# A change to a kernel

A Trainium2 kernel in raw Bass. Each change is traced through the code before it is run; then its result is given, and at the end why.

## The inputs

The reference program's inputs, by name, type and shape:

~~~text
L0_attn_a_x: float32 [4, 512, 512]
L0_attn_a_Wq: float32 [512, 512]
L0_attn_a_Wk: float32 [512, 128]
L0_attn_a_Wv: float32 [512, 128]
L0_attn_a_Wo: float32 [512, 512]
L0_attn_b_Wq: float32 [512, 512]
L0_attn_b_bq: float32 [512]
L0_attn_b_Wk: float32 [512, 512]
L0_attn_b_bk: float32 [512]
L0_attn_b_Wv: float32 [512, 512]
L0_attn_b_bv: float32 [512]
L0_attn_b_Wo: float32 [512, 512]
L0_attn_b_bo: float32 [512]
L0_ffn_gate_q: int32 [1376, 512]
L0_ffn_gate_scale: float32 [1376]
L0_ffn_gate_A: float32 [512, 32]
L0_ffn_gate_B: float32 [32, 1376]
L0_ffn_up_q: int32 [1376, 512]
L0_ffn_up_scale: float32 [1376]
L0_ffn_up_A: float32 [512, 32]
L0_ffn_up_B: float32 [32, 1376]
L0_ffn_down_q: int32 [512, 1376]
L0_ffn_down_scale: float32 [512]
L0_ffn_down_A: float32 [1376, 32]
L0_ffn_down_B: float32 [32, 512]
~~~

## The kernel

This version passes the check below. Parts that the changes do not touch are left out, as marked.

~~~python
from contextlib import ExitStack
import numpy as np
import concourse.bass as bass
from concourse import mybir
F32 = mybir.dt.float32
F32R = mybir.dt.float32r
BF16 = mybir.dt.bfloat16
F16 = mybir.dt.float16
I32 = mybir.dt.int32
ALU = mybir.AluOpType
ACT = mybir.ActivationFunctionType
AX_X = mybir.AxisListType.X
P = 128
BATCH, T, D = 4, 512, 512
NT = T // P
KD = D // P
HEADS, HD = 32, 16
# ... lines 18 to 25 left out
STK = PARTS * HD
MAXROW = STK
ROWS = STK + 3
VW = HD + 1
# ... lines 30 to 35 left out
    def __init__(self, sem, per_batch, credit=0):
        self.sem, self.per_batch, self.credit = sem, per_batch, credit
    def at(self, b, k):
        return b * self.per_batch + (k + self.credit)
class Phase:
# ... lines 41 to 47 left out
    def __exit__(self, *failed):
        if failed[0] is None:
# ... lines 50 to 55 left out
class Ring:
    def __init__(self, ctx, phase, nc, name, uses, slots, columns, slot_of=None, early=None):
        self.slots = slots
        self.psum = ctx.enter_context(nc.psum_tensor(f"{name}_ring", [P, slots, columns], F32))
        slot_of = slot_of or {u: i % slots for i, u in enumerate(uses)}
# ... lines 61 to 72 left out
    def give_credits(self, eng):
        for s in range(self.slots):
            eng.sem_inc(self.freed[s].sem, 1)
# ... lines 76 to 108 left out
class Norm:
    def __init__(self, ctx, phase, nc, name, identf, x_dram):
        sb = lambda n, s, d: ctx.enter_context(nc.sbuf_tensor(f"{name}_{n}", s, d))
        sem = lambda n: phase.semaphore(f"{name}_{n}")
        self.ring = Ring(ctx, phase, nc, f"{name}_norm", [f"X{t}" for t in range(NT)], 2, D)
# ... lines 114 to 116 left out
        self.xt = sb("xt", [P, 2, KD, T], F32R)
# ... lines 118 to 127 left out
        self.rstd_made = Signal(sem("rstd_made"), NT)
# ... lines 129 to 136 left out
    def statistics(self, dve, b, t):
# ... lines 138 to 140 left out
        dve.sem_inc(self.stats_seen, 1)
# ... lines 142 to 145 left out
    def root(self, pool, b, t):
        pool.wait_ge(self.var_made.sem, self.var_made.at(b, t + 1))
        pool.tensor_tensor(self.rstd[:, t:t + 1], self.var[:, t:t + 1], self.power[:], ALU.pow)\
            .then_inc(self.rstd_made.sem, 1)
    def normalise(self, dve, b, t):
        dve.wait_ge(self.rstd_made.sem, self.rstd_made.at(b, t + 1))
        if t >= 2:
            self.ring.read(dve, b, f"X{t - 2}")
        dve.tensor_scalar(self.xn[:, t % 2, :], self.x[:, t, :], self.mv[:, t, 0:1],
                          self.rstd[:, t:t + 1], ALU.subtract, ALU.mult).then_inc(self.normed.sem, 1)
    def transpose(self, pe, b, t):
        out = self.ring.take(pe, b, f"X{t}")
        pe.wait_ge(self.normed.sem, self.normed.at(b, t + 1))
        for f in range(KD):
            mm = pe.transpose(out[:, f * P:(f + 1) * P], self.xn[:, t % 2, f * P:(f + 1) * P],
                              self.identf[:])
        mm.then_inc(self.ring.is_filled(f"X{t}"), 1)
    def split_hi(self, act, b, t):
        src = self.ring.read(act, b, f"X{t}").rearrange("p (f t) -> p f t", f=KD)
        act.copy(self.xt[:, 0, :, t * P:(t + 1) * P], src).then_inc(self.hi_made.sem, 1)
    def split_lo(self, dve, b, t):
        src = self.ring.read(dve, b, f"X{t}").rearrange("p (f t) -> p f t", f=KD)
        dve.wait_ge(self.hi_made.sem, self.hi_made.at(b, t + 1))
        tok = slice(t * P, (t + 1) * P)
        dve.tensor_tensor(self.xt[:, 1, :, tok], src, self.xt[:, 0, :, tok].bitcast(F32), ALU.subtract)\
           .then_inc(self.ring.is_free(f"X{t}"), 1)
def passes(pe, out, pairs, start=True, stop=True):
    for i, (w, x) in enumerate(pairs):
        mm = pe.matmul(out, w, x, start=start and i == 0, stop=stop and i == len(pairs) - 1)
    return mm
class Timetable:
    SUB = 5
    def __init__(self, units, plan, head, n_parts):
# ... lines 179 to 183 left out
        pure = max(head) + n_parts + 2
        self.head = ([None] * pure + line(0, 0, self.cut), dict(head))
        self.head[1].update({pure + j: [(k, bb, u, t) for k, bb, u, t in plan.get(j, []) if bb == 0]
# ... lines 187 to 189 left out
        for pos, (b, s, i) in enumerate(body):
# ... lines 191 to 195 left out
        last[n + 3] = [("C", 0, 0, KD - 1)]
# ... lines 197 to 201 left out
        for pos in range(len(region[0])):
# ... lines 203 to 205 left out
    def turned(self, region, pos, lag=0):
# ... lines 207 to 211 left out
class Banks:
    def __init__(self, phase, name, psum, n, table):
# ... lines 214 to 216 left out
        before = [0] * n
        for key, region, times in (("head", table.head, 1), ("body", table.body, BATCH - 1),
                                   ("tail", table.tail, 1)):
            names = table.names(region)
            per = [len(range(i, len(names), n)) for i in range(n)]
            self.base[key] = (list(before), per)
            self.places[key] = {u: (i % n, i // n) for i, u in enumerate(names)}
# ... lines 224 to 240 left out
    def all_emptied(self, eng, where, uses, take=None):
        skip = None if take is None else self.places[where[0]][take][0]
# ... lines 243 to 250 left out
def attention(nc, phase, name, consts, x_dram, y_dram, w_dram, kv_heads, units, plan, head,
              rope_dram=None, bias_dram=None, biassel_dram=None):
    identf, identb, mask_qk = consts
    rope, biased = rope_dram is not None, bias_dram is not None
    rep = HEADS // kv_heads
    HU, KU = HEADS // units, kv_heads // units
    NQ, NKV = HU * HD, KU * HD
# ... lines 258 to 260 left out
    NST = HU + KU
    TPARTS = -(-NST // 8)
# ... lines 263 to 266 left out
    XB = NT if rope else 2
    VHEADS = 4
    GROUPS = KU // VHEADS
    VSLOTS = 2 if rope else 5
    MAXIMA, TASKS = 3, 2
    table = Timetable(units, plan, head, TPARTS)
    HI, LO = 0, 1
    SLOT_HI, SLOT_MID, Q_LO, K_LO = 2, 3, 5, 1
    with ExitStack() as ctx:
        sb = lambda n, s, d: ctx.enter_context(nc.sbuf_tensor(f"{name}_{n}", s, d))
        sem = lambda n: phase.semaphore(f"{name}_{n}")
# ... lines 278 to 280 left out
        banks = Banks(phase, name, ctx.enter_context(nc.psum_tensor(f"{name}_tasks", [P, TASKS, 512], F32)),
                      TASKS, table)
        x = sb("x", [P, XB, D], F32)
        res = sb("res", [P, 2, D], F32)
        xt = sb("xt", [P, 2, KD, T], F32R)
        ct = sb("ct", [P, 2, KD, T], F32R)
        cx = sb("ctx", [P, 2, NT, P], F32)
        w = sb("w", [P, 2, KD, WN], F32R)
        stacks = sb("stacks", [ROWS, 2, NST, T], BF16)
        v = sb("v", [P, VSLOTS, NT, VHEADS, VW], F32)
        staged = sb("staged", [P, NT, NST, PARTS, HD], BF16)
# ... lines 292 to 302 left out
        region = sb("region", [P, 2 * 2 * SUB * EW], F32)
        probs = region[:].rearrange("p (q i n) -> p q i n", q=2, i=2 * SUB)
        wraw = region[:, 0:KD * WN].rearrange("p (f n) -> p f n", f=KD)
        if rope:
            trig = sb("trig", [P, NT, 2, HD], F32)
            turned = sb("turned", [P, 2, NQ + NKV], F32)
        if biased:
            biasraw, biashi = (region[:, KD * WN + i * D:KD * WN + (i + 1) * D] for i in range(2))
            selraw = region[:, KD * WN + 2 * D:KD * WN + 2 * D + (units + 1) * P + 1]
# ... lines 312 to 314 left out
        w_loaded = [sem(f"w{f}_loaded") for f in range(KD)]
        w_hi_made, w_lo_made = sem("w_hi_made"), sem("w_lo_made")
        extra_loaded, extra_hi, extra_made = sem("extra_loaded"), sem("extra_hi"), sem("extra_made")
        ones_set, bias_cleared, av_cleared = sem("ones_set"), sem("bias_cleared"), sem("av_cleared")
# ... lines 319 to 326 left out
        rstd_made = Signal(sem("rstd_made"), NT)
# ... lines 328 to 337 left out
        waited = sem("pool_waited")
        cut_off = Signal(sem("cut_off"), SUB * PAIRS)
        nmax_chain = Signal(sem("nmax_chain"), 3 * PAIRS)
        nmax_split = Signal(sem("nmax_split"), PAIRS, 1)
        CHUNKS = SUB * PAIRS // 2
        scores_filled = [Signal(sem(f"scores{i}_filled"), CHUNKS) for i in range(2)]
        scores_freed = [Signal(sem(f"scores{i}_freed"), CHUNKS, 1) for i in range(2)]
        MB = 6 // MAXIMA
        maxima_filled = [Signal(sem(f"maxima{i}_filled"), MB * PAIRS) for i in range(MAXIMA)]
        maxima_freed = [Signal(sem(f"maxima{i}_freed"), MB * PAIRS, 1) for i in range(MAXIMA)]
        av_made = Signal(sem("av_made"), QUADS, 4)
        av_copied = Signal(sem("av_copied"), QUADS, 1)
        rows_filled = Signal(sem("rows_filled"), PAIRS, 1)
        rows_made = Signal(sem("rows_made"), PAIRS)
        rden_made = Signal(sem("rden_made"), QUADS)
        def head_at(kind):
            return [pos for pos, tasks in head.items() if any(x[0] == kind for x in tasks)]
        def split_cols(ap):
            return ap.rearrange("p (h d) -> p h d", d=HD)
        def unit(s):
            return s // STEPS
        def v_slot(b, u, g):
            return (b * units * GROUPS + u * GROUPS + g) % VSLOTS
        def heads(s, i):
            h = 2 * (s % STEPS) + i
            return h, HU + h // rep, h // rep
        def stack_out(copy, eng, where, u, t, p):
            n = min(8, NST - 8 * p)
            src = banks.read(eng, where, ("T", u, t, p)).bitcast(BF16)[0:STK, 0:n * P]
            copy(stacks[0:STK, u % 2, 8 * p:8 * p + n, t * P:(t + 1) * P],
                 src.rearrange("p (h t) -> p h t", t=P)).then_inc(banks.is_free(where, ("T", u, t, p)), 1)
        if rope:
            MAXIMA_AT = ((2, (0,)), (2, (1,)), (2, (2,)), (2, (3,)), (2, (4, 5)))
# ... lines 371 to 377 stand in the diff
            if s + ahead < PAIRS:
                return b, s + ahead
            return (b + 1, s + ahead - PAIRS) if region is table.body else None
        def preceding(region, b, s, back):
            if s >= back:
                return b, s - back
            return (b - 1, s - back + PAIRS) if region is table.body else None
        def x_ahead(region):
            return (5, 4, 2) if rope and region is not table.head else (3, 2, 1)
        block = ctx.enter_context(nc.Block())
        def whole(eng, part):
            part(table.head, ("head", 0), 0)
            for b in range(BATCH - 1):
                part(table.body, ("body", b), b)
            part(table.tail, ("tail", 0), BATCH - 1)
        @block.sync
        def _(sp):
            for i in range(2):
                sp.sem_inc(stored[i].sem, 16)
            def load(b, t):
                sp.wait_ge(xhi_made.sem, xhi_made.at(b, t + 1 - XB))
                sp.dma_start(x[:, t % XB, :], x_dram[b, t]).then_inc(x_loaded[t].sem, 16)
            for t in range(XB):
                load(0, t)
            sp.dma_start(wraw[:, :, 0:NU], w_dram[:, :, 0:NU]).then_inc(first_w_loaded, 16)
            if rope:
                sp.dma_start(trig[:].rearrange("p t a d -> p (t a d)"), rope_dram).then_inc(extra_loaded, 16)
            if biased:
                sp.wait_ge(bias_cleared, 1)
                sp.dma_start(biasraw[0:2 * (units + 1), :], bias_dram).then_inc(extra_loaded, 16)
                sp.dma_start(selraw, biassel_dram).then_inc(extra_loaded, 16)
            def other_weights(fs):
                for f in fs:
                    sp.dma_start(wraw[:, f, NU:WN], w_dram[:, f, NU:WN]).then_inc(w_loaded[f], 16)
            other_weights((0, 1))
            for t in range(XB, NT):
                load(0, t)
            other_weights((2, 3))
            for t in range(NT - XB):
                load(1, t)
            def next_tokens(b, more):
                for t in range(NT - XB, NT):
                    load(b + 1, t)
                if more:
                    for t in range(NT - XB):
                        load(b + 2, t)
            def residual(where, b):
                def load(t):
                    sp.wait_ge(stored[t % 2].sem, stored[t % 2].at(b, 16 * (t // 2)))
                    sp.dma_start(res[:, t % 2, :], x_dram[b, t]).then_inc(res_loaded[t % 2].sem, 16)
                load(0)
                load(1)
                for t in range(NT):
                    banks.emptied(sp, where, ("O", 0, t, 0))
                    sp.dma_start(y_dram[b, t], res[:, t % 2, :]).then_inc(stored[t % 2].sem, 16)
                    if t + 2 < NT:
                        load(t + 2)
            for b in range(BATCH - 2):
                next_tokens(b, True)
                residual(("body", b), b)
            next_tokens(BATCH - 2, False)
            residual(("body", BATCH - 2), BATCH - 2)
            residual(("tail", 0), BATCH - 1)
            for i in range(2):
# ... lines 442 to 451 stand in the diff
                pool.wait_ge(rows_filled.sem, rows_filled.at(b, s - 1))
                pool.sem_inc(waited, 1)
                pool.tensor_copy(np_[:, :, :, 0], nm).then_inc(nmax_chain.sem, 1)
                pool.wait_ge(nmax_chain.sem, nmax_chain.at(b, 3 * s + 1))
                pool.tensor_tensor(nr, nm, np_[:, :, :, 0], ALU.subtract).then_inc(nmax_chain.sem, 1)
                pool.wait_ge(nmax_chain.sem, nmax_chain.at(b, 3 * s + 2))
                pool.sem_inc(waited, 1)
                pool.tensor_copy(np_[:, :, :, 1], nr).then_inc(nmax_chain.sem, 1)
                pool.wait_ge(nmax_chain.sem, nmax_chain.at(b, 3 * s + 3))
                pool.tensor_tensor(np_[:, :, :, 2], nr, np_[:, :, :, 1], ALU.subtract)\
                    .then_inc(nmax_split.sem, 1)
            def causal(b, s, i):
                sbk, nth = (SUB * s + i) % 2, (SUB * s + i) // 2
                chunk = probs[:, s // 2 % 2, SUB * (s % 2) + i, :]
                pool.wait_ge(scores_freed[sbk].sem, scores_freed[sbk].at(b, nth + 1))
                pool.sem_inc(waited, 1)
                for at in ((0,), (0,), (0, 384), (0, 384), (0, 256))[i]:
                    last = pool.affine_select(out=chunk[:, at:at + P], in_=chunk[:, at:at + P],
                                              compare_op=ALU.is_ge, fill=0.0, base=0, pattern=[[1, P]],
                                              channel_multiplier=-1)
                last.then_inc(cut_off.sem, 1)
            def replicate(b, u, t):
                k = u * NT + t
                st = staged[:, t]
                hi, mid = st[:, :, SLOT_HI:SLOT_HI + 1, :], st[:, :, SLOT_MID, :]
                pool.tensor_copy(st[:, 0:HU, 0:2, :], hi[:, 0:HU].broadcast_to([P, HU, 2, HD]))
                pool.tensor_copy(st[:, 0:HU, 4, :], mid[:, 0:HU])
                pool.tensor_copy(st[:, HU:NST, 4:6, :], hi[:, HU:NST].broadcast_to([P, KU, 2, HD]))
                pool.tensor_copy(st[:, HU:NST, 0, :], mid[:, HU:NST]).then_inc(replicated.sem, 1)
            def part(region, where, b0):
                for pos, step in enumerate(region[0]):
                    for _, bb, _, t in table.started(region, pos + x_ahead(region)[1], 0, "X"):
# ... lines 484 to 489 stand in the diff
                        pool.wait_ge(mid_made.sem, mid_made.at(b0 + bb, k + 1))
                        pool.tensor_tensor(staged[:, t, 0:HU, Q_LO, :], split_cols(r[:, 0:NQ]),
                                           staged[:, t, 0:HU, SLOT_MID, :], ALU.subtract)
                        pool.tensor_tensor(staged[:, t, HU:NST, K_LO, :], split_cols(r[:, NQ:NQ + NKV]),
                                           staged[:, t, HU:NST, SLOT_MID, :], ALU.subtract)\
                            .then_inc(low_made.sem, 1)
                        replicate(b0 + bb, u, t)
                    if step is not None:
                        bs, s, i = step
                        ahead, ks = MAXIMA_AT[i]
                        after = following(region, b0 + bs, s, ahead)
                        if 5 in ks and after is not None:
                            split_max(*after)
                        causal(b0 + bs, s, i)
                    elif region is table.head and region[0][pos + 1] is not None:
                        split_max(0, 0)
                        if FIRST == 6:
                            split_max(0, 1)
            whole(pool, part)
        @block.scalar
        def _(act):
            for sems in (banks.freed, [f.sem for f in scores_freed + maxima_freed]):
                for one in sems:
                    act.sem_inc(one, 1)
            act.sem_inc(av_made.sem, 4)
            act.sem_inc(av_copied.sem, 1)
            act.sem_inc(xhi_made.sem, XB)
            act.sem_inc(low_made.sem, 2)
            act.sem_inc(nmax_split.sem, 1)
            act.sem_inc(rows_filled.sem, 1)
            def first_weights():
                act.wait_ge(first_w_loaded, 16)
                act.copy(w[:, HI, :, 0:NU], wraw[:, :, 0:NU]).then_inc(w_hi_made, 1)
                if biased:
                    act.wait_ge(extra_loaded, 32)
                    act.copy(biashi.bitcast(F32R), biasraw)
                    act.copy(sel[:].rearrange("p a n -> p (a n)"), selraw[:, 0:(units + 1) * P])\
                       .then_inc(extra_hi, 1)
            def other_weights(f):
                act.wait_ge(w_loaded[f], 16)
                act.copy(w[:, HI, f, NU:WN], wraw[:, f, NU:WN]).then_inc(w_hi_made, 1)
            def copy_context(b, n):
                act.wait_ge(av_made.sem, av_made.at(b, n + 1))
                act.wait_ge(rden_made.sem, rden_made.at(b, n))
                act.copy(avs[:], av[:]).then_inc(av_copied.sem, 1)
            def part(region, where, b0):
                for pos, step in enumerate(region[0]):
# ... lines 537 to 545 stand in the diff
                    if step is not None:
                        bs, s, i = step
                        if i == 0 and s % 2 == 1 and (before := preceding(region, b0 + bs, s, 3)) is not None:
                            copy_context(before[0], before[1] // 2)
                    elif region is table.tail and region[0][pos - 1] is not None:
                        copy_context(b0, QUADS - 1)
                    for _, u, t, p in table.turned(region, pos, 1):
                        if p >= 1:
                            stack_out(act.copy, act, where, u, t, p)
                    for kind, bb, _, t in table.started(region, pos, 1, "X", "C"):
                        src = banks.read(act, where, (kind, 0, t, 0))
                        if kind == "X":
                            act.copy(xt[:, HI, :, t * P:(t + 1) * P], src.rearrange("p (f t) -> p f t", f=KD))\
                               .then_inc(xhi_made.sem, 1)
                        else:
                            act.copy(ct[:, HI, t, :], src).then_inc(chi_made.sem, 1)
                    for _, bb, u, t in table.started(region, pos, 1, "P"):
                        psum = banks.read(act, where, ("P", u, t, 0))
                        if not rope:
                            act.copy(staged[:, t, :, SLOT_HI, :], split_cols(psum[:, 0:NQ + NKV]))\
                               .then_inc(qk_hi.sem, 1)
                        act.wait_ge(av_made.sem, av_made.at(b0 + bb, (u * GROUPS + GROUPS - VSLOTS) * (QPU // GROUPS)))
                        for g in range(GROUPS):
                            c = NQ + NKV + g * VHEADS * HD
                            last = act.copy(v[:, v_slot(b0 + bb, u, g), t, :, 0:HD],
                                            split_cols(psum[:, c:c + VHEADS * HD]))
                        last.then_inc(v_hi.sem, 1)
                    if step is not None:
                        bs, s, i = step
                        b = b0 + bs
                        sbk, nth = (SUB * s + i) % 2, (SUB * s + i) // 2
                        if i == 0 and s % 2 == 0:
                            act.wait_ge(av_made.sem, av_made.at(b, s // 2 - 1))
# ... lines 579 to 581 left out
                    if rope:
                        for _, bb, u, t in table.started(region, pos, 2, "P"):
# ... lines 584 to 587 left out
                    for _, bb, u, t in table.started(region, pos, 3 if rope else 2, "P"):
                        k = u * NT + t
                        if rope:
# ... lines 591 to 597 left out
        def _(dve):
# ... lines 599 to 602 left out
            def first_weights():
# ... lines 604 to 610 left out
                if rope:
                    dve.wait_ge(extra_loaded, 16)
            def other_weights(f):
                dve.wait_ge(w_hi_made, 2 + f)
                dve.tensor_tensor(w[:, LO, f, NU:WN], wraw[:, f, NU:WN], w[:, HI, f, NU:WN].bitcast(F32),
                                  ALU.subtract).then_inc(w_lo_made, 1)
            def statistics(b, t):
# ... lines 618 to 620 left out
                dve.sem_inc(stats_seen, 1)
# ... lines 622 to 625 left out
            def normalise(b, t):
                dve.wait_ge(rstd_made.sem, rstd_made.at(b, t + 1))
                dve.tensor_scalar(x[:, t % XB, :], x[:, t % XB, :], mv[:, t, 0:1], rstd[:, t:t + 1],
                                  ALU.subtract, ALU.mult).then_inc(normed.sem, 1)
            def rotate(where, b, u, t):
                k, n = u * NT + t, NST
                q = banks.read(dve, where, ("P", u, t, 0))[:, 0:NQ + NKV]
                q = q.rearrange("p (h a d) -> p h a d", a=2, d=HD // 2)
                shape = [P, n, HD // 2]
                ta = turned[:, 0, :].rearrange("p (h a d) -> p h a d", a=2, d=HD // 2)
                tb = turned[:, 1, :].rearrange("p (h a d) -> p h a d", a=2, d=HD // 2)
                dve.wait_ge(low_made.sem, low_made.at(b, k - 1))
                for a in range(2):
                    half = slice(a * HD // 2, (a + 1) * HD // 2)
# ... lines 640 to 647 left out
            def remainder(where, b, u, t):
                k = u * NT + t
                dst = rest[:, k % 2, 0:NQ + NKV]
                if rope:
# ... lines 652 to 656 left out
                dve.tensor_tensor(split_cols(dst), split_cols(src), staged[:, t, :, SLOT_HI, :], ALU.subtract)\
                   .then_inc(qk_rest.sem if rope else banks.is_free(where, ("P", u, t, 0)), 1)
# ... lines 659 to 668 left out
                    qt = 1 + k // 2
                    last = dve.tensor_reduce(nm[:, qt, h:h + 1], src[:, 0:(qt + 1) * P], AX_X, ALU.max,
                                             negate=True)
                last.then_inc(maxima_freed[mb].sem, 1)
            def max_rows(b, s):
                dve.wait_ge(rows_filled.sem, rows_filled.at(b, s + 1))
                src = av[MAXROW:MAXROW + 3, :].bitcast(BF16)
                h, _, _ = heads(s, 0)
                dve.tensor_copy(stacks[MAXROW:MAXROW + 3, unit(s) % 2, h:h + 2, :],
                                src.rearrange("p (h t) -> p h t", t=T)).then_inc(rows_made.sem, 1)
            def finish(where, b, n):
                src = banks.read(dve, where, ("F", 0, n, 0)).rearrange("p (g c) -> p g c", c=QROWS)
                dve.reciprocal(rden[:, n % 2, :], src[:, :, HD]).then_inc(rden_made.sem, 1)
                dve.wait_ge(rden_made.sem, rden_made.at(b, n + 1))
                at = n % 2 * QUAD * HD
                dst = cx[:, n // 2 % 2, :, at:at + QUAD * HD].rearrange("p t (h d) -> p t h d", d=HD)
                rd = rden[:, n % 2, :].rearrange("p (t h) -> p t h", h=QUAD).unsqueeze(3).broadcast_to([P, NT, QUAD, HD])
                dve.tensor_tensor(dst, src[:, :, 0:HD].rearrange("p (t h) d -> p t h d", h=QUAD), rd, ALU.mult)\
                   .then_inc(banks.is_free(where, ("F", 0, n, 0)), 1)
            def maxima_of(region, b, s, i):
                ahead, ks = MAXIMA_AT[i]
                if (after := following(region, b, s, ahead)) is not None:
                    for k in ks:
                        reduce_max(*after, k)
            def tokens_of(region, pos, b0):
                stats_ahead, _, norm_ahead = x_ahead(region)
                for _, bb, _, t in table.started(region, pos + stats_ahead, 0, "X"):
                    statistics(b0 + bb, t)
                for _, bb, _, t in table.started(region, pos + norm_ahead, 0, "X"):
                    normalise(b0 + bb, t)
            def part(region, where, b0):
                for pos, step in enumerate(region[0]):
# ... lines 701 to 708 stand in the diff
                        if i == ROWS_AT and (after := following(region, b, s, 1)) is not None:
                            max_rows(*after)
                    for _, bb, _, n in table.started(region, pos, 1, "F"):
                        finish(where, b0 + bb, n)
                    for _, u, t, p in table.turned(region, pos, 1):
                        if p == 0:
                            stack_out(dve.tensor_copy, dve, where, u, t, p)
                    for kind, bb, _, t in table.started(region, pos, 1, "X", "C"):
                        src, tok = banks.read(dve, where, (kind, 0, t, 0)), slice(t * P, (t + 1) * P)
                        if kind == "X":
                            src = src.rearrange("p (f t) -> p f t", f=KD)
                            dve.wait_ge(xhi_made.sem, xhi_made.at(b0 + bb, t + 1))
                            lo, hi = xt[:, LO, :, tok], xt[:, HI, :, tok]
                        else:
                            dve.wait_ge(chi_made.sem, chi_made.at(b0 + bb, t + 1))
                            lo, hi = ct[:, LO, t, :], ct[:, HI, t, :]
                        dve.tensor_tensor(lo, src, hi.bitcast(F32), ALU.subtract)\
                           .then_inc(banks.is_free(where, (kind, 0, t, 0)), 1)
                    for _, bb, _, t in table.started(region, pos, 1, "O"):
                        y = banks.read(dve, where, ("O", 0, t, 0))
                        dve.wait_ge(res_loaded[t % 2].sem, res_loaded[t % 2].at(b0 + bb, 16 * (t // 2 + 1)))
                        dve.tensor_tensor(res[:, t % 2, :], y, res[:, t % 2, :], ALU.add)\
                           .then_inc(banks.is_free(where, ("O", 0, t, 0)), 1)
                    for _, bb, u, t in table.started(region, pos, 1, "P"):
                        dve.wait_ge(v_hi.sem, v_hi.at(b0 + bb, u * NT + t + 1))
                        if rope:
                            rotate(where, b0 + bb, u, t)
                        else:
                            remainder(where, b0 + bb, u, t)
                    if step is not None:
                        maxima_of(region, b, s, i)
                    tokens_of(region, pos, b0)
                    if rope:
                        for _, bb, u, t in table.started(region, pos, 2, "P"):
                            remainder(where, b0 + bb, u, t)
                    if step is None:
# ... lines 745 to 758 stand in the diff
                pairs = [(src[:, a, f, tok], w[:, c, f, c0:c0 + n]) for f in range(KD) for a, c in THREE]
                if biased:
                    pairs.append((sel[:, bias_row, :], bias[:, 0:n]))
                return passes(pe, out, pairs)
            def block_scores(out, lhs, rhs, mask, diag):
                pe.matmul(out, lhs, rhs, start=True, stop=False, skip_group_check=True)
                return pe.matmul(out[:, diag:diag + P], identb[:], mask[:], start=False, stop=True,
                                 skip_group_check=True)
            def max_scores(b, s, k):
                mb, nth = k % MAXIMA, MB * s + k // MAXIMA
                pe.wait_ge(maxima_freed[mb].sem, maxima_freed[mb].at(b, nth))
                st, (h, hk, _) = stacks[:, unit(s) % 2], heads(s, k % 2)
                for qt in ((0, 1) if k < 2 else (1 + k // 2,)):
                    n, at = (qt + 1) * P, P if qt == 1 else 0
                    mm = block_scores(maxima[:, mb, at:at + n], st[0:STK, h, qt * P:(qt + 1) * P],
                                      st[0:STK, hk, 0:n], mask_qk, qt * P)
                mm.then_inc(maxima_filled[mb].sem, 1)
            def max_transposes(b, s):
                pe.wait_ge(av_copied.sem, av_copied.at(b, (s - 2) // 2))
                pe.wait_ge(nmax_split.sem, nmax_split.at(b, s + 1))
                out = av[MAXROW:MAXROW + 3, :].bitcast(BF16)
                for i in range(2):
                    for qt in range(NT):
                        c = i * T + qt * P
                        mm = pe.transpose(out[:, c:c + P], nparts[:, s % 2, qt, i, 0:3], identb[:])
                mm.then_inc(rows_filled.sem, 1)
            def exp_scores(b, s, i):
                sbk, nth = (SUB * s + i) % 2, (SUB * s + i) // 2
                pe.wait_ge(scores_freed[sbk].sem, scores_freed[sbk].at(b, nth))
                if i == 0:
                    pe.wait_ge(rows_made.sem, rows_made.at(b, s + 1))
                st = stacks[:, unit(s) % 2]
# ... lines 791 to 816 left out
            def transposes(where, b, kind, t):
                out = banks.take(pe, where, (kind, 0, t, 0))
                if kind == "X":
# ... lines 820 to 822 left out
                for i in range(NT):
                    src = x[:, t % XB, i * P:(i + 1) * P] if kind == "X" else cx[:, t % 2, i, :]
                    mm = pe.transpose(out[:, i * P:(i + 1) * P], src, identf[:])
                mm.then_inc(banks.is_filled(where, (kind, 0, t, 0)), 1)
            def part(region, where, b0):
                for pos, step in enumerate(region[0]):
                    if step is not None:
                        bs, s, i = step
                        b = b0 + bs
                        exp_scores(b, s, i)
                        if i == TRANSPOSE_AT and (after := following(region, b, s, 1)) is not None:
                            max_transposes(*after)
                        ahead, ks = MAXIMA_AT[i]
                        if (after := following(region, b, s, ahead)) is not None:
# ... lines 837 to 842 left out
                        if i == VALUES_AT and s % 2 == 0 and (before := preceding(region, b, s, 1)) is not None:
                            values(before[0], before[1] // 2, following(region, b, s, 1) is not None)
                    for _, bb, _, n in table.started(region, pos, 0, "F"):
                        pe.wait_ge(av_copied.sem, av_copied.at(b0 + bb, n + 1))
                        context(where, n)
                    for kind, bb, u, t in table.started(region, pos, 0, "X", "C", "P", "O"):
                        bt = b0 + bb
                        if kind in "XC":
                            transposes(where, bt, kind, t)
                        elif kind == "P":
                            out = banks.take(pe, where, ("P", u, t, 0))
                            if u == 0:
                                if region is table.head and t == 0:
                                    pe.wait_ge(w_lo_made, 1)
                                    if biased:
                                        pe.wait_ge(extra_made, 1)
                                banks.all_emptied(pe, where, [("X", 0, t, 0)], take=("P", u, t, 0))
                            elif region is table.head and t == 0:
                                pe.wait_ge(w_lo_made, 1 + KD)
                            project(out[:, 0:NU], xt, t, u * NU, NU, u)\
                                .then_inc(banks.is_filled(where, ("P", u, t, 0)), 1)
                        else:
                            out = banks.take(pe, where, ("O", 0, t, 0))
                            banks.all_emptied(pe, where, [("C", 0, KD - 1, 0)], take=("O", 0, t, 0))
                            project(out, ct, t, OO, D, units)\
                                .then_inc(banks.is_filled(where, ("O", 0, t, 0)), 1)
                    for bb, u, t, p in table.turned(region, pos):
                        if p == 0:
                            k = u * NT + t
                            pe.wait_ge(replicated.sem, replicated.at(b0 + bb, k + 1))
                            pe.wait_ge(low_made.sem, low_made.at(b0 + bb, k + 1))
                        out = banks.take(pe, where, ("T", u, t, p)).bitcast(BF16)
                        for h in range(min(8, NST - 8 * p)):
                            src = staged[:, t, 8 * p + h].rearrange("p s d -> p (s d)")
                            mm = pe.transpose(out[0:STK, h * P:(h + 1) * P], src, identb[:])
                        mm.then_inc(banks.is_filled(where, ("T", u, t, p)), 1)
                    if step is None:
# ... lines 880 to 889 stand in the diff
            whole(pe, part)
def ffn(nc, phase, name, consts, x_dram, y_dram, gate_dram, up_dram, down_dram, scales_dram, dscale_dram, xa_dram,
        gb_dram, ub_dram, da_dram, db_dram):
    identf = consts[0]
    uses = [u for n in range(NI) for u in (f"G{n}", f"U{n}")]
    slots = {u: i % 3 for i, u in enumerate(uses)}
    slots.update({"Y0": 2, "DA": 0, "A": 1, "Y1": 0, "Y2": 1, "Y3": 2})
    uses += ["Y0", "DA", "A", "Y1", "Y2", "Y3"]
    HI, LO = 0, 1
    RAWS = 3
    with ExitStack() as ctx:
        sb = lambda n, s, d: ctx.enter_context(nc.sbuf_tensor(f"{name}_{n}", s, d))
        sem = lambda n: phase.semaphore(f"{name}_{n}")
        ring = Ring(ctx, phase, nc, name, uses, 3, 2 * T, slots, "A")
        norm = Norm(ctx, phase, nc, name, identf, x_dram)
        xt = norm.xt
        codes = sb("codes", [P, 2, KD, INTER], F32R)
        dcodes = sb("dcodes", [P, NI, D], F32R)
        raw = sb("raw", [P, RAWS, INTER], I32)
        res = raw[:].rearrange("p i n -> p (i n)").bitcast(F32)[:, 0:NT * D]
        res = res.rearrange("p (t d) -> p t d", t=NT)
        scales = sb("scales", [P, 2, NI], F32)
        dscale = sb("dscale", [P, D], F32)
        xa_raw = sb("xa_raw", [P, KD * 2 * RANK], F32)
        xa = sb("xa", [P, KD, 2, 2 * RANK], F32R)
        da_raw = sb("da_raw", [P, NI * RANK], F32)
        da = sb("da", [P, NI, 2, RANK], F32R)
        lr_b = [sb(f"{k}_b", [4 * RANK, c], F32R) for k, c in (("gate", INTER), ("up", INTER), ("down", D))]
        lr_x = [sb(f"{k}_x", [4 * RANK, T], F32R) for k in ("gate", "up", "down")]
        ht = sb("ht", [P, 2, NI, T], F32R)
        work = sb("work", [P, 11 * T], F32)
        gate = work[:, 0:T]
# ... lines 922 to 965 left out
        def _(sp):
            for t in range(NT):
                sp.sem_inc(stored[t].sem, 16)
# ... lines 969 to 1023 left out
        def _(act):
# ... lines 1025 to 1028 left out
            act.sem_inc(hid_lo.sem, 2)
# ... lines 1030 to 1087 left out
        def _(dve):
# ... lines 1089 to 1138 left out
            dve.sem_inc(ring.is_filled("Y2"), 1)
            dve.sem_inc(ring.is_free("Y2"), 1)
            def batch(b, ahead, first=False):
# ... lines 1142 to 1181 left out
                else:
                    ring.emptied(dve, b, f"U{NI - 1}")
                    dve.sem_inc(ring.is_filled("A"), 1)
                    dve.sem_inc(ring.is_free("A"), 1)
# ... lines 1186 to 1201 left out
        def _(pe):
# ... lines 1203 to 1205 left out
            def first_factor(b):
                out = ring.take(pe, b, "A")
                for t in (2, 3):
                    norm.ring.emptied(pe, b + 1, f"X{t}")
                passes(pe, out[0:4 * RANK, 0:T], [(xa[:, f].rearrange("p a r -> p (a r)"), xt[:, c, f, :])
                                                  for f in range(KD) for c in (HI, LO)])\
                    .then_inc(ring.is_filled("A"), 1)
            first_factor(-1)
            def batch(b, ahead, first=False):
                for n in range(NI):
                    r = rows(n)
                    cols = slice(n * P, n * P + r)
                    for j in range(2):
# ... lines 1219 to 1221 left out
                        passes(pe, out[0:r, 0:T], [(codes[:, j, f, cols], xt[:, c, f, :])
                                                   for f in range(KD) for c in (HI, LO)])
# ... lines 1224 to 1281 left out
        with Phase(nc) as phase:
            ffn(nc, phase, "f1", consts, mid[0], mid[1], *feed)
        with Phase(nc) as phase:
            attention(nc, phase, "ab", consts, mid[1], mid[2], d["wb"], HEADS, UNITS_B, PLAN_B, HEAD_B,
                      bias_dram=d["bias"], biassel_dram=d["biassel"])
        with Phase(nc) as phase:
            ffn(nc, phase, "f2", consts, mid[2], d["y"], *feed)
def timed(*tasks):
    plan = {}
    for j, kind, bb, u, t in tasks:
        plan.setdefault(j, []).append((kind, bb, u, t))
    return plan
UNITS_A, UNITS_B = 2, 4
BATCH_SLOTS = Timetable.SUB * PAIRS
def late(first, step, kind):
    every = [first + step * i for i in range(BATCH_SLOTS // step)]
    return [(j % BATCH_SLOTS, kind, -(j // BATCH_SLOTS), 0, i) for i, j in enumerate(every)]
CONTEXT = [*late(16, 10, "F"), *late(33, 20, "C")]
PLAN_A = timed(
    *[(j, "P", 0, 1, t) for t, j in enumerate((4, 9, 15, 21))], *CONTEXT,
    *[(j, "T", 0, 1, t) for t, j in enumerate((10, 17, 22, 28))],
    *[(j, "O", -1, 0, t) for t, j in enumerate((14, 20, 25, 32))],
    *[(j, "X", 1, 0, t) for t, j in enumerate((40, 45, 50, 54))],
    *[(j, "P", 1, 0, t) for t, j in enumerate((44, 49, 55, 60))],
    *[(j, "T", 1, 0, t) for t, j in enumerate((51, 57, 62, 68))],
)
PLAN_B = timed(
    *[(20 * (u - 1) + j, "P", 0, u, t) for u in range(1, 4) for t, j in enumerate((0, 2, 4, 6))],
    *late(17, 10, "F"), *late(33, 20, "C"),
    *[(20 * (u - 1) + j, "T", 0, u, t) for u in range(1, 4) for t, j in enumerate((5, 7, 9, 11))],
    *[(j, "O", -1, 0, t) for t, j in enumerate((14, 15, 16, 17))],
    *[(j, "X", 1, 0, t) for t, j in enumerate((50, 53, 56, 59))],
    *[(60 + j, "P", 1, 0, t) for t, j in enumerate((0, 2, 4, 6))],
# ... lines 1315 to 1328 stand in the diff
    from concourse.bass_utils import run_bass_kernel_spmd
    a = {k.removeprefix("L0_"): np.asarray(v) for k, v in inputs.items()}
    def by_feature(w):
        n = -(-w.shape[0] // P)
        w = np.pad(w, ((0, n * P - w.shape[0]), (0, 0)))
        return np.ascontiguousarray(w.reshape(n, P, -1).transpose(1, 0, 2))
    inv = (1.0 / np.float32(ROPE_BASE) ** (np.arange(0, HD, 2, dtype=np.float32) / np.float32(HD)))
    freqs = np.arange(T, dtype=np.float32)[:, None] * inv.astype(np.float32)[None]
    cos, sin = np.cos(freqs).astype(np.float32), np.sin(freqs).astype(np.float32)
    trig = np.stack([np.concatenate([cos, cos], 1), np.concatenate([-sin, sin], 1)], 1)
    trig = trig.reshape(NT, P, 2 * HD).transpose(1, 0, 2).reshape(P, -1)
    n_rows = UNITS_B + 1
    biassel = np.zeros((P, n_rows * P + 1), np.float32)
    for j in range(n_rows):
        biassel[2 * j:2 * j + 2, j * P:(j + 1) * P] = 1.0
    biassel[1:2 * n_rows:2, -1] = -1.0
    def by_unit(q, k, v, units):
        parts = [np.split(m, units, axis=-1) for m in (q, k, v)]
        return [m[u] for u in range(units) for m in parts]
    wa = [a[f"attn_a_W{k}"] for k in "qkvo"]
    wb = [a[f"attn_b_W{k}"].T for k in "qkvo"]
    bias = by_unit(*[a[f"attn_b_b{k}"] for k in "qkv"], UNITS_B)
    bias = [np.pad(np.concatenate(bias[3 * u:3 * u + 3]), (0, D - 3 * D // UNITS_B)) for u in range(UNITS_B)]
    arrays = {
        "x": a["attn_a_x"].reshape(BATCH, NT, P, D),
        "wa": by_feature(np.concatenate(by_unit(*wa[:3], UNITS_A) + [wa[3]], 1)),
        "wb": by_feature(np.concatenate(by_unit(*wb[:3], UNITS_B) + [wb[3]], 1)),
        "trig": trig,
        "bias": np.repeat(np.stack(bias + [a["attn_b_bo"]]), 2, axis=0),
        "biassel": biassel,
        "gate_q": by_feature(a["ffn_gate_q"].T),
        "up_q": by_feature(a["ffn_up_q"].T),
        "down_q": by_feature(a["ffn_down_q"].T).reshape(P, -1),
# ... lines 1362 to 1380 left out
~~~

## The check

Each version is built for the chip and then run in the instruction-level simulator with its race detector on. The run must end, and the outputs must be finite and agree with the reference within bounds. A version can fail by a data race, a semaphore race, a deadlock, NaN or inf, wrong values, a read of memory that it has not written, or a refusal by the build. The simulator fills memory that was never written with NaN and refuses most reads of bytes that still belong to an earlier tile.

## Change 1, to the kernel above

~~~diff
--- before.py
+++ after.py
@@ -371,7 +371,8 @@
         else:
             MAXIMA_AT = ((2, (0,)), (2, (1,)), (2, (2,)), (2, (3,)), (2, (4, 5)))
         FIRST_W = min(head_at("P"))
-        OTHER_W = [max(head_at("P")) + 2 + 2 * f for f in range(KD)]
+        OTHER_HI = (8, 10, 12, 13) if rope else (11, 12, 15, 16)
+        OTHER_LO = (15, 17, 19) if rope else (14, 15, 17)
         FIRST = sum(len(ks) for ahead, ks in MAXIMA_AT if ahead == 2)
         TRANSPOSE_AT, ROWS_AT, VALUES_AT = 2, 3, 4
         def following(region, b, s, ahead):
@@ -442,10 +443,13 @@
                 sp.wait_ge(stored[i].sem, stored[i].at(BATCH, 0))
         @block.gpsimd
         def _(pool):
-            pool.memset(stacks[MAXROW:ROWS, :, HU:NST, :], 1.0).then_inc(ones_set, 1)
-            pool.wait_ge(ones_set, 1)
-            pool.memset(v[:, :, :, :, HD:HD + 1], 1.0).then_inc(ones_set, 1)
-            pool.wait_ge(ones_set, 2)
+            def write_ones():
+                pool.wait_ge(rstd_made.sem, rstd_made.at(0, 2))
+                pool.sem_inc(waited, 1)
+                pool.memset(stacks[MAXROW:ROWS, :, HU:NST, :], 1.0).then_inc(ones_set, 1)
+                pool.wait_ge(ones_set, 1)
+                pool.memset(v[:, :, :, :, HD:HD + 1], 1.0).then_inc(ones_set, 1)
+                pool.wait_ge(ones_set, 2)
             def split_max(b, s):
                 nm, nr, np_ = nmax[:, s % 2], nrest[:, s % 2], nparts[:, s % 2]
                 pool.wait_ge(maxima_freed[-1].sem, maxima_freed[-1].at(b, MB * (s + 1)))
@@ -484,6 +488,8 @@
                         pool.wait_ge(var_made.sem, var_made.at(b0 + bb, t + 1))
                         pool.tensor_tensor(rstd[:, t:t + 1], var[:, t:t + 1], power[:], ALU.pow)\
                             .then_inc(rstd_made.sem, 1)
+                    if region is table.head and pos == head_at("X")[1] - 1:
+                        write_ones()
                     for _, bb, u, t in table.started(region, pos, 3 if rope else 2, "P"):
                         k = u * NT + t
                         r = rest[:, k % 2, :]
@@ -537,9 +543,9 @@
                     if region is table.head:
                         if pos == FIRST_W:
                             first_weights()
-                        if pos in OTHER_W:
-                            other_weights(OTHER_W.index(pos))
-                        if pos == OTHER_W[-1] + 1:
+                        if pos in OTHER_HI:
+                            other_weights(OTHER_HI.index(pos))
+                        if step is not None and region[0][pos - 1] is None:
                             if biased:
                                 act.wait_ge(extra_made, 1)
                             act.wait_ge(w_lo_made, 1 + KD)
@@ -701,8 +707,8 @@
                     if region is table.head:
                         if pos == FIRST_W:
                             first_weights()
-                        if pos in OTHER_W:
-                            other_weights(OTHER_W.index(pos))
+                        if pos in OTHER_LO:
+                            other_weights(OTHER_LO.index(pos))
                     if step is not None:
                         bs, s, i = step
                         b = b0 + bs
@@ -745,14 +751,16 @@
                         if region is table.head and region[0][pos + 1] is not None:
                             for k in range(6):
                                 reduce_max(0, 0, k)
-                            max_rows(0, 0)
                             for k in range(FIRST):
+                                if k == 3:
+                                    other_weights(KD - 1)
+                                if k == 4:
+                                    max_rows(0, 0)
                                 reduce_max(0, 1, k)
             whole(dve, part)
         @block.tensor
         def _(pe):
             THREE = ((HI, HI), (LO, HI), (HI, LO))
-            pe.wait_ge(ones_set, 2)
             pe.wait_ge(av_cleared, 1)
             def project(out, src, t, c0, n, bias_row):
                 tok = slice(t * P, (t + 1) * P)
@@ -880,10 +888,12 @@
                         if region is table.head and region[0][pos + 1] is not None:
                             banks.all_emptied(pe, where, [("T", 0, t, p)
                                                           for t in range(NT) for p in range(TPARTS)])
+                            pe.wait_ge(ones_set, 2)
                             for k in range(6):
                                 max_scores(0, 0, k)
-                            max_transposes(0, 0)
                             for k in range(FIRST):
+                                if k == 4:
+                                    max_transposes(0, 0)
                                 max_scores(0, 1, k)
                         if region is table.tail and region[0][pos - 1] is not None:
                             values(b0, QUADS - 1, False)
@@ -1315,14 +1325,14 @@
     *[(60 + j, "T", 1, 0, t) for t, j in enumerate((5, 7, 9, 11))],
 )
 HEAD_A = timed(
-    *[(3 + t, "X", 0, 0, t) for t in range(NT)],
-    *[(7 + 2 * t, "P", 0, 0, t) for t in range(NT)],
-    *[(14 + 2 * t, "T", 0, 0, t) for t in range(NT)],
+    *[(j, "X", 0, 0, t) for t, j in enumerate((3, 4, 7, 9))],
+    *[(6 + 2 * t, "P", 0, 0, t) for t in range(NT)],
+    *[(13 + 2 * t, "T", 0, 0, t) for t in range(NT)],
 )
 HEAD_B = timed(
-    *[(j, "X", 0, 0, t) for t, j in enumerate((3, 4, 8, 9))],
-    *[(11 + 2 * t, "P", 0, 0, t) for t in range(NT)],
-    *[(18 + 2 * t, "T", 0, 0, t) for t in range(NT)],
+    *[(j, "X", 0, 0, t) for t, j in enumerate((3, 4, 9, 10))],
+    *[(j, "P", 0, 0, t) for t, j in enumerate((6, 7, 12, 13))],
+    *[(j, "T", 0, 0, t) for t, j in enumerate((11, 13, 16, 18))],
 )
 def kernel(**inputs):
     import concourse.bacc as bacc
~~~

### Trace

1. Hunks in order.
 - `OTHER_W` becomes `OTHER_HI` (ScalarE positions) and `OTHER_LO` (three VectorE positions); touches `w`, `wraw`, `w_hi_made`, `w_lo_made`.
 - Pool's two memsets of ones move into `write_ones()`, behind `rstd_made`; touches `stacks`, `v`, `ones_set`.
 - `write_ones()` is called at `head_at("X")[1] - 1`.
 - ScalarE: hi copies at `OTHER_HI`; the `w_lo_made` wait moves to the first real step.
 - VectorE: lo parts at `OTHER_LO`.
 - VectorE's last idle head position: `other_weights(KD - 1)` at k=3, `max_rows(0, 0)` at k=4; the early PE wait on `ones_set` goes.
 - PE: `ones_set` wait before the first `max_scores`; `max_transposes(0, 0)` at k=4.
 - `HEAD_A` and `HEAD_B` get new positions.

2. Head lengths. `pure = max(head) + n_parts + 2`. For the rope-free phase HU=8, KU=8, NST=16, TPARTS=2, so pure = 18+2+2 = 22 and the last idle position is 21. For rope the largest head position is 19; with TPARTS at least 2, pure is at least 23. Every position in `OTHER_HI` (at most 16) and `OTHER_LO` (at most 19) lies below pure, so all of them are visited. Both printed `MAXIMA_AT` values give FIRST = 6, so k=3 and k=4 both occur.

3. Weight counts. ScalarE raises `w_hi_made` to 1 in `first_weights`, then 2, 3, 4, 5. VectorE's `dve.wait_ge(w_hi_made, 2 + f)` asks 2, 3, 4 at rope 15, 17, 19 (hi copies at 8, 10, 12) and at rope-free 14, 15, 17 (hi copies at 11, 12, 15). f=3 asks 5 in the idle block, with hi copies at 13 and 16. Each lo position trails its hi position. `first_weights` on VectorE is left out; the PE waits `w_lo_made` 1 and `1 + KD` fit one increment there plus four here.

4. Could probabilities overwrite raw weights? `probs` and `wraw` share `region`. ScalarE's new test `step is not None and region[0][pos - 1] is None` is true at pos = pure, and `act.wait_ge(w_lo_made, 1 + KD)` precedes that step's exp. Pool's `causal` waits on `scores_freed`, so it comes later. The biased phase's extra regions stay behind `extra_made`. Those bytes are protected.

5. Could that wait lock? `w_lo_made` = 5 needs VectorE at k=3, after `reduce_max(0,1,0..2)`, which need PE's `max_scores`, which need the T tasks emptied. In rope-free the last T parts are at 18 and 19, and ScalarE copies part 1 at 20, before it blocks at 22. In rope the two spare positions in `pure` do the same. PE's second wait for 5, at `elif region is table.head and t == 0`, is at or after pure. No cycle.

6. The first-maxima order. PE issues six scores for s=0, then (1,0) to (1,3), then `max_transposes(0,0)`. Score (1,3) uses bank 0 with nth = 3 and waits for 4: one credit plus frees of (0,0), (0,3), (1,0). VectorE frees (1,0) before its k=3 block. The transposes wait `nmax_split` = 2, the credit plus Pool's `split_max(0,0)`, which needs `maxima_freed[2]` = 3, met after (0,5). VectorE's `max_rows` at k=4 waits `rows_filled` = 2, and PE issues those transposes ahead of score (1,4). Score (1,4) needs bank 1 at 4, met by (0,1), (0,4), (1,1). Pool's `split_max(0,1)` then waits for 5 on bank 2, after (1,5). The chain moves forward.

7. Does the later `max_rows` let a row be read stale? `exp_scores(0,0,0)` still waits `rows_made.at(0, 1)`, so the first read follows the copy. `av_copied.at(0, -1)` is 0, and `av_cleared` is still awaited.

8. `write_ones` timing. X starts at 3 and 4 in both heads, so Pool makes the two rstd values at positions 1 and 2 (`x_ahead` is 3, 2, 1 in the head). At position 3 it waits `rstd_made` = 2, its own earlier increments. `head_at` keeps insertion order, and X is listed first, so index 1 is 4. The wait cannot starve.

9. Can someone read ones too early? The ones sit in `stacks[MAXROW:ROWS, :, HU:NST, :]` and `v[..., HD]`. `max_scores` reads `0:STK` only; `exp_scores` and `values` follow PE's `pe.wait_ge(ones_set, 2)` at the last idle head position. VectorE's `max_rows` writes h below HU, not HU:NST. `stack_out` writes partitions `0:STK`.

10. Can the `v` memset collide with ScalarE's `v` copies? They are no longer ordered for t=0, nor in the rope-free head for t=1, but write columns HD and 0:HD, disjoint bytes interleaved in one tensor. A detector working on bounding ranges would object. The passing code already has such a pair: the DMA into `wraw[:, f, NU:WN]` is unordered with ScalarE's strided read `wraw[:, :, 0:NU]`, which waits only for `first_w_loaded`. Interleaving alone is therefore tolerated.

11. New rope head: X 3,4,7,9; P 6,8,10,12; T 13,15,17,19. The two task banks alternate X0, X1, P0, X2, P1, X3, P2, P3. P0 needs X0, emptied at 4; P2 at 10 needs X2, emptied at 8. X3 needs X2's bank back, also at 8. P to T stays seven apart, as before.

12. New rope-free head: X 3,4,9,10; P 6,7,12,13; T 11,13,16,18. `x` has two slots; load 2 waits for X0's hi copy at 4, and statistics for X2 run at 6. The weight loads for f=2,3 queue behind loads of tokens 2 and 3, which need only X0 and X1. P0's low parts run on Pool at 8, P1's at 9, P2's at 14, P3's at 15; T starts at 11, 13, 16, 18, each later. `rest` alternates by k; P2's remainder at 13 follows Pool's work at 8.

13. Position 13 holds P3 and T1 part 0. PE takes P3, freed by P2's remainder at 13, then T1 part 0, freed by ScalarE's T0 part 1 copy at 13. VectorE at 14 reads the T first, but PE does not need P3 released to issue it. `Timetable.names` is left out; the body plan already overlaps P with T part 1 at position 6, so mixed positions are served.

14. Weights at position 6: `first_weights` on both engines is at `FIRST_W` = 6, and PE's P0 waits `w_lo_made` 1 and, when biased, `extra_made`. Their loads do not depend on PE reaching P0.

15. Nothing traced fails. The riskiest new access is Pool's late write of ones, closed for readers by `pe.wait_ge(ones_set, 2)` and for writers by disjoint columns. The remaining doubt lies in the omitted bodies of `Timetable`, `Banks` and `reduce_max`. The forecast is that the version passes.

Verdict before the run: it passes the check (chance of passing: 82 in 100).

### Result

The version passed the check. It also gave the right result on a Trainium2 chip.

## Why change 1 passed

A near version failed with a data race:

~~~text
RaceCondition: Serialization hazard (Pool instruction with Q7 core 6 writing SBUF partitions 96-111 then Pool instruction with Q7 core 0 writing SBUF partitions 96-111): the earlier instruction is Pool instruction #1060 and engine Pool is only synchronized with Pool instructions through #1054 when the current instruction issues; two Q7 cores both reading, or both writing, the same 16 SBUF partitions at the same time can corrupt data and hang the Pool engine (seen on trn2 hardware). Make the Pool engine wait for the earlier instruction's completion before it issues the current one.
Earlier instruction:
[cut]
~~~

From that version to this one:

~~~diff
--- before.py
+++ after.py
@@ -445,5 +445,5 @@
         def _(pool):
             def write_ones():
-                pool.wait_ge(rstd_made.sem, rstd_made.at(0, NT))
+                pool.wait_ge(rstd_made.sem, rstd_made.at(0, 2))
                 pool.sem_inc(waited, 1)
                 pool.memset(stacks[MAXROW:ROWS, :, HU:NST, :], 1.0).then_inc(ones_set, 1)
@@ -489,5 +489,5 @@
                         pool.tensor_tensor(rstd[:, t:t + 1], var[:, t:t + 1], power[:], ALU.pow)\
                             .then_inc(rstd_made.sem, 1)
-                    if region is table.head and pos == max(head_at("X")) - 1:
+                    if region is table.head and pos == head_at("X")[1] - 1:
                         write_ones()
                     for _, bb, u, t in table.started(region, pos, 3 if rope else 2, "P"):
~~~

The fragile place is Pool's memset of `stacks[MAXROW:ROWS, :, HU:NST, :]`. It starts at `MAXROW`, likely partition 96, so its Q7 core 0 writes partitions 96-111. In a Pool instruction starting at partition 0, core 6 writes them. The message states the rule: Pool must wait for the earlier instruction's completion. The Trainium skill's GPSIMD page likewise says consecutive Pool instructions are no barrier between cores.

Here `pos == head_at("X")[1] - 1` is 3. Pool's last rstd, t=1, is issued at position 2, and `pool.wait_ge(rstd_made.sem, rstd_made.at(0, 2))` waits for it. No staged work precedes it: P starts at 6, and Pool handles it two positions later, or three with rope.

The near version used `max(head_at("X")) - 1`. In `HEAD_B` that is 9, while rstd t=3 is issued at 8, before that position's P work: two subtractions into `staged`, then `replicate`'s four copies. Waiting for rstd count 4 does not cover those six. Likely #1054 is that rstd and #1060 the last copy; the gap is six. With rope, position 8 precedes Pool's first P work at 9.

After the memsets, the waits for `ones_set` 1 and 2 cover what follows. The kernel before the change had the memsets first in Pool's printed stream, with the same two waits.

The trace in hindsight. The forecast was right, but its reasons miss the main risk. Step 8 came nearest: it has rstd at positions 1 and 2 and the wait for 2 at position 3, yet asks only whether the wait can starve, not which Q7 cores write the memset's partitions. Step 15 names `pe.wait_ge(ones_set, 2)` and disjoint columns; neither orders Pool against itself. Steps 11 and 13 rest on the left-out `Timetable` and `Banks`, and step 12 on a left-out part of `remainder` for reuse of `rest`. The pass settles step 10's doubt for this checker: interleaved columns of `v` were not reported. The chip run gave right results, which shows no corruption in that run.

To carry over. When a Pool write with a nonzero start partition is moved among other Pool instructions, list those issued since the last one Pool waited for, and check whether different Q7 cores touch the same 16 partitions.
